# A change to a kernel

A Trainium2 kernel in raw Bass. Each change is traced through the code before it is run; then its result is given, and at the end why.

## The inputs

The reference program's inputs, by name, type and shape:

~~~text
x: float32 [8, 128, 128]
cond_8: float32 [8, 8]
L0_cond_W_base: float32 [128, 128]
L0_cond_b_base: float32 [128]
L0_cond_As: float32 [8, 16, 128]
L0_cond_Bs: float32 [8, 128, 16]
L0_ffn_router_w: float32 [8, 128]
L0_ffn_w1: float32 [8, 512, 128]
L0_ffn_b1: float32 [8, 512]
L0_ffn_w2: float32 [8, 128, 512]
L0_ffn_b2: float32 [8, 128]
L1_cond_W_up: float32 [8, 256, 128]
L1_cond_b_up: float32 [8, 256]
L1_cond_W_gate: float32 [8, 256, 128]
L1_cond_b_gate: float32 [8, 256]
L1_cond_W_down: float32 [8, 128, 256]
L1_cond_b_down: float32 [8, 128]
L1_ffn_Wg: float32 [128, 8]
L1_ffn_W1: float32 [8, 128, 512]
L1_ffn_b1: float32 [8, 512]
L1_ffn_W2: float32 [8, 512, 128]
L1_ffn_b2: float32 [8, 128]
~~~

## The kernel

This version passes the check below. Parts that the changes do not touch are left out, as marked.

~~~python
from contextlib import ExitStack
import numpy as np
import concourse.bass as bass
from concourse import mybir
P = 128
T, C = 1024, 128
NC = T // P
E = 8
R = 16
F = 512
NF = F // P
FW = F + NF
H = 256
K = 2
LORA_SCALE = 32.0 / R
RING = 4
WB_RING = 4
NB = K * T // P
NPAIR = NB + E - 1
CAP = 256
NH = CAP // P
ROW = C + E
PLANES = 6
NJ = P // E
DIGITS = [2.0 ** -(5 + 4 * s) for s in range(6)]
STEPS = len(DIGITS)
NEG = -3.0e38
F32 = mybir.dt.float32
BF16 = mybir.dt.bfloat16
I32 = mybir.dt.int32
I16 = mybir.dt.int16
U32 = mybir.dt.uint32
ALU = mybir.AluOpType
ACT = mybir.ActivationFunctionType
AX = mybir.AxisListType
_WIDTHS = [("ident", P), ("tri", P), ("iota", P), ("rev", E), ("pcol", 1), ("lt", NC * E), ("le", E),
           ("slotj", NPAIR), ("dval", K * NC), ("cval", NC), ("same", P), ("coarse", 2), ("steps", STEPS)]
_AT, _n = {}, 0
for _name, _w in _WIDTHS:
    _AT[_name] = (_n, _n + _w)
    _n += _w
CONSTS = _n
BO, RT, CR, WB, LA, BB = 0, P, P + E, P + 2 * E, 2 * P + 2 * E, 3 * P + 2 * E
FIRST = BB + 1
B2R, C2R, CNR = 0, E * C, 2 * E * C
ROWS = CNR + NC * E
WU, WG, WD, BU, BG, BD = 0, H, 2 * H, 3 * H, 3 * H + 2, 3 * H + 4
CW = 3 * H + 5
def constants():
    t = np.zeros((P, CONSTS), np.float32)
    p = np.arange(P)
    def put(name, v):
        a, b = _AT[name]
        t[:, a:b] = v
    put("ident", np.eye(P))
    put("tri", p[:, None] < p[None, :])
    put("iota", p[None, :])
    put("rev", E - np.arange(E)[None, :])
    put("pcol", p[:, None])
    held = np.arange(NC * E) % E
    _n = NC * E
    a, b = _AT["lt"]
    t[:_n, a:b] = held[:, None] < held[None, :]
    a, b = _AT["le"]
    t[:_n, a:b] = held[:, None] <= np.arange(E)[None, :]
    put("slotj", P * np.arange(NPAIR)[None, :] + p[:, None])
    k, c = np.meshgrid(np.arange(K), np.arange(NC), indexing="ij")
    put("dval", (P * c + T * k).reshape(1, -1))
    put("cval", P * np.arange(NC)[None, :])
    put("same", p[:, None] // NJ == p[None, :] // NJ)
    put("coarse", (p[:, None] % NJ + 1 + NJ * np.arange(2)[None, :]) * DIGITS[0])
    put("steps", (p[:, None] % NJ + 1) * np.array(DIGITS)[None, :])
    return t
def adaln_moe(nc, xT, x, first, second, rows, w1, w2, cond_w, gate_w, v1, c1, v2, consts, out):
    with ExitStack() as ctx:
        def sb(name, shape, dt=F32):
            return ctx.enter_context(nc.sbuf_tensor(name, shape, dt))
        def sem(name):
            return ctx.enter_context(nc.semaphore(name))
        rows0 = nc.dram_tensor("rows0", (T, C), F32).ap()
        rows1 = nc.dram_tensor("rows1", (T, ROW), F32).ap()
        picked = nc.dram_tensor("picked", (K * T, C), F32).ap()
        plane = [nc.dram_tensor(f"plane{e}", (T, C), F32).ap() for e in range(PLANES)]
        bank = [ctx.enter_context(nc.psum_tensor(f"bank{i}", [P, 512], F32)) for i in range(8)]
        xT_sb = sb("xT_sb", [P, T])
        x_sb = sb("x_sb", [P, NC, C])
        first_sb = sb("first_sb", [P, FIRST])
        bT_sb = first_sb[:, BO:BO + E * R]
        rt_sb = first_sb[:, RT:RT + E]
        cr_sb = first_sb[:, CR:CR + NC]
        wb_sb = first_sb[:, WB:WB + C]
# ... lines 92 to 105 left out
        crow = crow_sb[:].rearrange("p (b e) -> p b e", e=E)
        def const(name):
            a, b = _AT[name]
            return cst[:, a:b]
# ... lines 110 to 113 left out
        ones = sb("ones", [P, P], BF16)
        same = sb("same", [P, P], BF16)
        cr2 = sb("cr2", [P, NC])
        m1s = sb("m1s", [P, NC, E])
# ... lines 118 to 131 left out
        passed = sb("passed", [P, E])
        pairc = sb("pairc", [P, NPAIR, E])
        pairx = sb("pairx", [P, NPAIR])
        pairs_ = sb("pairs_", [P, NPAIR])
        paire = sb("paire", [P, NPAIR])
        pairm = sb("pairm", [P, NPAIR])
        exi = sb("exi", [1, NPAIR], I32)
        psel = sb("psel", [P, K, NC, E])
        posk = sb("posk", [P, K * NC], I16)
# ... lines 141 to 160 left out
        got = sb("got", [P, K, NC, C])
# ... lines 162 to 173 left out
        cexp = sb("cexp", [1, NC], I32)
        x1T = sb("x1T", [P, 2, P])
        su = sb("su", [P, 2, 2, P])
        hid = sb("hid", [P, 2, 2, P])
        dT = w_eff
        row = sb("row", [P, NC, ROW])
        sc = sb("sc", [P, NC, E])
        th = got[:, 0].rearrange("p c d -> p (c d)")
        scT = got[:, 1].rearrange("p c d -> p (c d)")
        reached = bsc[:].bitcast(BF16)[:, 0:T]
        count = sb("count", [P, 1])
        coarse_n = sb("coarse_n", [P, 2, NC])
        coarse_sum = sb("coarse_sum", [P, 2])
        coarse_enough = sb("coarse_enough", [P, 2], BF16)
        enough = sb("enough", [P, 1], BF16)
        tau = sb("tau", [P, 1])
        thr = sb("thr", [P, 1])
        ahead = sb("ahead", [P, 1])
        gteq = sb("gteq", [P, 2, NC * E], BF16)
        pe_ = sb("pe_", [P, NC, E])
        pg_ = sb("pg_", [P, NC, E])
        past = sb("past", [P, NC, E])
        posi = sb("posi", [P, NC * E], I16)
        half = sb("half", [P, NC * E], I16)
        loc1 = sb("loc1", [P, E, NC], I16)
        one1 = slot1h[:].rearrange("p s i -> p (s i)").rearrange("p (r s c) -> p r s c", r=2, c=NC)
        hlf1h = sb("hlf1h", [P, NC * E, NH], BF16)
        hlfv = sb("hlfv", [P, NC, E, 2, NH], BF16)
        idx1 = sb("idx1", [P, E * NH], I32)
        xg = sb("xg", [P, E * NH, ROW])
        xsT = xg[:].rearrange("p i r -> p (i r)")[:, 0:NB * P]
        xgT = sb("xgT", [P, 2, CAP])
        h1T = sb("h1T", [P, 2, NF, CAP])
        yb = sb("yb", [P, 2, NH, C])
        Y1_RING = NC // NH
        y1 = x_sb[:].rearrange("p (r h) c -> p r h c", h=NH)
        in_first, in_xT, in_const, in_second, in_w1, in_w2, in_x, in_cw = (sem(n) for n in (
            "in_first", "in_xT", "in_const", "in_second", "in_w1", "in_w2", "in_x", "in_cw"))
        in_gw, in_v, in_crow, in_b2, in_c2b = sem("in_gw"), sem("in_v"), sem("in_crow"), sem("in_b2"), sem("in_c2b")
        in_w1_late, in_w2_late = sem("in_w1_late"), sem("in_w2_late")
        dve = sem("dve_steps")
        consts_ready = sem("consts_ready")
        cexp_ready = sem("cexp_ready")
        cr2_ready, m1_ready, m1s_ready, g_ready, gmat_ready, logits = (sem(n) for n in (
            "cr2_ready", "m1_ready", "m1s_ready", "g_ready", "gmat_ready", "logits"))
        bsc_ready, w_summed, w_eff_ready, cols_ready = (sem(n) for n in (
            "bsc_ready", "w_summed", "w_eff_ready", "cols_ready"))
        hlf1h_ready, hlfv_ready = sem("hlf1h_ready"), [sem("hlfv_ready_0"), sem("hlfv_ready_1")]
        blk1h_ready, blkv_ready = sem("blk1h_ready"), [sem("blkv_ready_0"), sem("blkv_ready_1")]
        projected, c_tok_ready, rows0_written = sem("projected"), sem("c_tok_ready"), sem("rows0_written")
        mask_ready, prefix, onehots, slots = (sem(n) for n in ("mask_ready", "prefix", "onehots", "slots"))
        idx_ready, exi_ready, shift_ready, exp_ready = (sem(n) for n in (
            "idx_ready", "exi_ready", "shift_ready", "exp_ready"))
        held_in, held_ready, sidx_ready, pairm_ready, y0_cleared, yt_ready = (sem(n) for n in (
            "held_in", "held_ready", "sidx_ready", "pairm_ready", "y0_cleared", "yt_ready"))
        gathered = [sem(f"gathered_{q}") for q in range(RING)]
        x_turned, xsT_ready, w1_now_ready, h_ready, hT_ready, y_ready, y_kept, scattered, xa_ready = (
            sem(n) for n in ("x_turned", "xsT_ready", "w1_now_ready", "h_ready", "hT_ready",
                             "y_ready", "y_kept", "scattered", "xa_ready"))
        PIECES = [(0, 1), (1, 2), (2, 4), (4, NC)]
        got_in = [sem(f"got_in_{h}") for h in range(len(PIECES))]
        x1_ready, x1_turned, x1T_ready, upgate, silu_ready, hid_ready, down, dT_ready = (sem(n) for n in (
            "x1_ready", "x1_turned", "x1T_ready", "upgate", "silu_ready", "hid_ready", "down", "dT_ready"))
        d_turned, row_ready, logits1, tanh_ready, scT_ready, s_turned, sc_ready, rows1_written = (sem(n) for n in (
            "d_turned", "row_ready", "logits1", "tanh_ready", "scT_ready", "s_turned", "sc_ready", "rows1_written"))
        enough_ready, counted, tau_ready, tau_spread, gteq_ready, prefix1, onehot1, slots1, idx1_ready = (sem(n) for n in (
            "enough_ready", "counted", "tau_ready", "tau_spread", "gteq_ready", "prefix1", "onehot1", "slots1", "idx1_ready"))
        gathered1 = [sem(f"gathered1_{e}") for e in range(E)]
        added = [sem(f"added_{e}") for e in range(E)]
        xg_turned, xgT_ready, h1_ready, h1T_ready, y1_ready, y1_kept, y1_sent = (sem(n) for n in (
            "xg_turned", "xgT_ready", "h1_ready", "h1T_ready", "y1_ready", "y1_kept", "y1_sent"))
        zero_ready, zeroed, out_ready, out_done = sem("zero_ready"), sem("zeroed"), sem("out_ready"), sem("out_done")
        part_in = [sem(f"part_in_{e}") for e in range(PLANES)]
        iota_ready, spread_ready, summed = sem("iota_ready"), sem("spread_ready"), sem("summed")
        W1_EARLY, W2_EARLY = 5, 4
        AHEAD = 4
        GATHERS_AHEAD = 5
        block = ctx.enter_context(nc.Block())
        @block.sync
        def _(sp):
            def load(dst, src, s):
                sp.dma_start(dst, src).then_inc(s, 16)
            load(first_sb[:], first, in_first)
            load(xT_sb[:], xT, in_xT)
            load(cst[:], consts, in_const)
            load(b_sb[:], second, in_second)
# ... lines 260 to 268 left out
            def load_cond(b):
                e = sp.value_load(cexp[0:1, b:b + 1], min_val=0, max_val=E - 1)
                load(cw_sb[:, b], cond_w[bass.ds(e, 1)].rearrange("o p w -> (o p) w"), in_cw)
# ... lines 272 to 290 left out
            for e in range(PLANES):
                load(plane[e].rearrange("(p r) d -> p (r d)", p=P), zero, zeroed)
            sp.wait_ge(row_ready, NC)
            sp.wait_ge(sc_ready, 2)
            load(rows1.rearrange("(c p) d -> p c d", p=P), row[:], rows1_written)
# ... lines 296 to 303 left out
        def _(pool):
            pool.wait_ge(idx_ready, 1)
            pool.wait_ge(rows0_written, 32)
            def rows_at(idx, i):
                return bass.IndirectOffsetOnAxis(ap=idx[:, i:i + 1].bitcast(U32), axis=0)
            def gather(b):
                if b >= RING:
                    pool.wait_ge(x_turned, b - RING + 1)
                pool.indirect_dma_start(out=xs[:, b % RING], out_offset=None, in_=rows0,
                                        in_offset=rows_at(gidx, b)).then_inc(gathered[b % RING], 16)
            def scatter(b):
                pool.wait_ge(y_kept, min(b + E, NPAIR))
                pool.indirect_dma_start(out=picked, out_offset=rows_at(sidx, b), in_=y0[:, b],
                                        in_offset=None).then_inc(scattered, 16)
            LAG = 13
            for b in range(NB):
# ... lines 320 to 330 left out
            def gather1(e):
                pool.wait_ge(idx1_ready, e + 1)
                for h in range(NH):
                    i = e * NH + h
                    pool.indirect_dma_start(out=xg[:, i], out_offset=None, in_=rows1,
                                            in_offset=rows_at(idx1, i)).then_inc(gathered1[e], 16)
            def add(e):
                for h in range(NH):
                    pool.wait_ge(y1_kept, NH * e + h + 1)
                    i = e * NH + h
                    pool.indirect_dma_start(out=plane[e], out_offset=rows_at(idx1, i), in_=y1[:, e % Y1_RING, h],
                                            in_offset=None).then_inc(added[e], 16)
            pool.wait_ge(hlf1h_ready, 1)
            pool.tensor_tensor(hlfv[:, :, :, 1], hlf1h[:].rearrange("p (c e) h -> p c e h", e=E),
                               const("cval").unsqueeze(2).unsqueeze(3).to_broadcast([P, NC, E, NH]), ALU.mult).then_inc(hlfv_ready[1], 1)
            pool.wait_ge(rows1_written, 16)
            for e in range(GATHERS_AHEAD):
# ... lines 348 to 354 left out
        def _(pe):
            ident = const("ident")
            def keep_warm(out_bank, n):
                for _ in range(n):
                    pe.matmul(out_bank[:], ones[:], ones[:].unsqueeze(1).to_broadcast([P, 4, P]), start=True, stop=True)
# ... lines 360 to 378 left out
            def sum_weights(g):
                pe.wait_ge(bsc_ready, 4 * g + 4)
                pe.matmul(bank[2 + g][:], a_sb, bsc[:, 512 * g:512 * g + 512], start=False, stop=True).then_inc(w_summed, 1)
            def project(g):
                pe.wait_ge(w_eff_ready, g + 1)
                for c in range(4 * g, 4 * g + 4):
                    mm = pe.matmul(bank[5 + g][:, P * (c % 4):P * (c % 4) + P], xT_sb[:, P * c:P * c + P],
                                   w_eff[:, P * c:P * c + P], start=True, stop=True)
                mm.then_inc(projected, 1)
            def running_counts(out_ap, m, width, last=True):
                pe.matmul(out_ap[:, 0:NC * width], tri[:], m[:, 0:NC * width], start=True, stop=False)
                for d in range(1, NC):
                    pe.matmul(out_ap[:, d * width:NC * width], ones[:], m[:, 0:(NC - d) * width],
                              start=False, stop=last and d == NC - 1)
# ... lines 393 to 413 left out
            def turn_x(b):
                pe.wait_ge(gathered[b % RING], 16 * (b // RING) + 16)
                if b >= 2:
                    pe.wait_ge(xsT_ready, b - 1)
                pe.transpose(bank[b % 2][:, 0:P], xs[:, b % RING], ident).then_inc(x_turned, 1)
            expert = {}
            def load_expert(j):
                expert[j] = pe.value_load(exi[0:1, j:j + 1], min_val=max(0, j - NB + 1), max_val=min(j, E - 1))
            def up(j):
                pe.wait_ge(w1_now_ready, j + 1)
                pe.wait_ge(xsT_ready, min(j, NB - 1) + 1)
                if j >= 2:
                    pe.wait_ge(hT_ready, j - 1)
                e = expert[j]
                for f in range(NF):
                    mm = pe.matmul(bank[2 + j % 2][:, P * f:P * f + P], w1_now[:, j % WB_RING, P * f:P * f + P],
                                   xsT[:, bass.ds((j - e) * P, P)], start=True, stop=True)
                mm.then_inc(h_ready, 1)
            def down0(j):
                e = expert[j]
                pe.wait_ge(hT_ready, j + 1)
                if j >= 2:
                    pe.wait_ge(yt_ready, j - 1)
                for f in range(NF):
                    mm = pe.matmul(bank[6 + j % 2][:, 0:C], hT[:, j % 2, P * f:P * f + P],
                                   w2_sb[:, bass.ds(e * (NF * C) + f * C, C)], start=(f == 0), stop=(f == NF - 1))
                mm.then_inc(y_ready, 1)
            pe.wait_ge(exi_ready, 1)
            load_expert(0)
            for j in range(NPAIR + 2):
                if j < NB:
                    turn_x(j)
                if 0 <= j - 1 < NPAIR:
                    up(j - 1)
                    if j < NPAIR:
                        load_expert(j)
                if j == 2:
                    pe.wait_ge(in_w2, 16)
                if j == 2 + W2_EARLY:
                    pe.wait_ge(in_w2_late, 16)
                if 0 <= j - 2 < NPAIR:
                    down0(j - 2)
            keep_warm(bank[0], 26)
            pe.wait_ge(in_cw, 16 * NC)
            def turn_x1(b):
                pe.wait_ge(x1_ready, b + 1)
                if b >= 1:
                    pe.wait_ge(x1T_ready, b)
                pe.transpose(bank[0][:, 0:P], x1[:, b], ident).then_inc(x1_turned, 1)
            def up_gate(b):
                pe.wait_ge(x1T_ready, b + 1)
                if b >= 2:
                    pe.wait_ge(hid_ready, b - 1)
                for m in range(4):
                    mm = pe.matmul(bank[2 + b % 2][:, P * m:P * m + P], cw_sb[:, b, P * m:P * m + P], x1T[:, b % 2],
                                   start=True, stop=True)
                mm.then_inc(upgate, 1)
            def down1(b):
                pe.wait_ge(hid_ready, b + 1)
                if b >= 2:
                    pe.wait_ge(dT_ready, b - 1)
                for h in range(2):
                    mm = pe.matmul(bank[4 + b % 2][:, 0:P], cw_sb[:, b, WD + P * h:WD + P * h + P],
                                   hid[:, b % 2, h], start=(h == 0), stop=(h == 1))
                mm.then_inc(down, 1)
            def turn_d(b):
                pe.wait_ge(dT_ready, b + 1)
                if b >= 1:
                    pe.wait_ge(row_ready, b)
                pe.transpose(bank[6][:, 0:P], dT[:, P * b:P * b + P], ident).then_inc(d_turned, 1)
                if b >= 2:
                    pe.wait_ge(tanh_ready, b - 1)
                pe.matmul(bank[(7, 1)[b % 2]][:, 0:P], gw_sb[:], dT[:, P * b:P * b + P],
                          start=True, stop=True).then_inc(logits1, 1)
            pe.wait_ge(in_gw, 32)
            for b in range(NC + 3):
                if b < NC:
                    turn_x1(b)
                if b == 0:
                    keep_warm(bank[7], 3)
                if 0 <= b - 1 < NC:
                    up_gate(b - 1)
                if 0 <= b - 2 < NC:
                    down1(b - 2)
                if 0 <= b - 3 < NC:
                    turn_d(b - 3)
            for c in range(NC):
                pe.wait_ge(scT_ready, c + 1)
                mm = pe.transpose(bank[2 + c // 4][:, P * (c % 4):P * (c % 4) + P], scT[:, P * c:P * c + P], ident)
                if c % 4 == 3:
                    mm.then_inc(s_turned, 1)
            pe.wait_ge(enough_ready, 1)
            for i in range(2):
                mm = pe.matmul(bank[4][:, 0:1], same[:], coarse_enough[:, i:i + 1], start=(i == 0), stop=(i == 1))
            mm.then_inc(counted, 1)
            for s in range(1, STEPS):
                pe.wait_ge(enough_ready, s + 1)
                pe.matmul(bank[4][:, 0:1], same[:], enough[:], start=True, stop=True).then_inc(counted, 1)
            pe.wait_ge(tau_ready, 1)
            pe.transpose(bank[5][:, 0:P], tau[:].to_broadcast([P, P]), ident).then_inc(tau_spread, 1)
            pe.wait_ge(gteq_ready, 1)
            running_counts(bank[2][:, 0:NC * E], gteq[:, 0], E)
            for d in range(NC):
                pe.matmul(bank[3][:, 0:NC * E], ones[:], gteq[:, 0, d * E:(d + 1) * E].unsqueeze(1).to_broadcast([P, NC, E]),
# ... lines 518 to 521 left out
            def find_slots(e):
                pe.wait_ge(onehot1, e + 1)
                if e:
                    pe.wait_ge(idx1_ready, e)
                for c in range(NC):
                    mm = pe.matmul(bank[1][:, 0:2 * NH], one1[:, e % 2, :, c],
                                   hlfv[:, c, e].rearrange("p v h -> p (v h)"), start=(c == 0), stop=(c == NC - 1))
                mm.then_inc(slots1, 1)
            def turn_xg(e):
                pe.wait_ge(gathered1[e], 16 * NH)
                if e >= 1:
                    pe.wait_ge(xgT_ready, e)
                for h in range(NH):
                    mm = pe.transpose(bank[0][:, P * h:P * h + P], xg[:, e * NH + h, 0:C], ident)
                mm.then_inc(xg_turned, 1)
            def up1(e, h):
                pe.wait_ge(xgT_ready, e + 1)
                u = 2 * e + h
                if u >= 3:
                    pe.wait_ge(h1T_ready, 2 * (u - 3) + 2)
                for f in range(2):
                    fc = 2 * h + f
                    mm = pe.matmul(bank[2 + u % 3][:, CAP * f:CAP * f + CAP], v1_sb[:, e, P * fc:P * fc + P],
                                   xgT[:, e % 2], start=True, stop=True)
                mm.then_inc(h1_ready, 1)
            def down_e(e):
                pe.wait_ge(h1T_ready, 4 * (e + 1))
                for h in range(NH):
                    if e >= 1:
                        pe.wait_ge(y1_ready, NH * (e - 1) + h + 1)
                    for f in range(NF):
                        mm = pe.matmul(bank[6 + h][:, 0:C], h1T[:, e % 2, f, P * h:P * h + P],
                                       v2_sb[:, e, f], start=(f == 0), stop=(f == NF - 1))
                    mm.then_inc(y1_sent, 1)
            def spread_out(e):
                for h in range(NH):
                    n = (e - PLANES) * NH + h
                    pe.wait_ge(spread_ready, n + 1)
                    pe.wait_ge(y1_kept, NH * e + h + 1)
                    for c in range(NC):
                        mm = pe.matmul(bank[(1, 5)[c // 4]][:, P * (c % 4):P * (c % 4) + P], spread1h[n][:, P * c:P * c + P],
                                       y1[:, e % Y1_RING, h], start=(n == 0 and c % 4 == 0), stop=(n == (E - PLANES) * NH - 1 and c % 4 == 3))
                        if n == (E - PLANES) * NH - 1 and c % 4 == 3:
                            mm.then_inc(summed, 1)
# ... lines 566 to 595 left out
        def _(act):
            act.wait_ge(in_second, 16)
            act.wait_ge(cr2_ready, 1)
            for c in range(NC):
                act.activation(bsc[:, C * c:C * c + C], b_sb[:], ACT.Identity, scale=cr2[:, c:c + 1]).then_inc(bsc_ready, 1)
            act.wait_ge(in_const, 16)
            act.activation(cols0, const("iota").unsqueeze(2).to_broadcast([P, P, K * NC]), ACT.Copy).then_inc(cols_ready, 1)
            for g in range(2):
                act.wait_ge(w_summed, g + 1)
                act.activation(w_eff[:, 512 * g:512 * g + 512], bank[2 + g][:], ACT.Copy).then_inc(w_eff_ready, 1)
            def take_c(g):
                act.wait_ge(projected, g + 1)
                act.activation(c_tok[:, 4 * g:4 * g + 4].rearrange("p c d -> p (c d)"), bank[5 + g][:], ACT.Copy).then_inc(c_tok_ready, 1)
            take_c(0)
            act.wait_ge(blk1h_ready, 1)
            act.activation(blkv[:, :, 0], blk1h[:], ACT.Identity, scale=const("pcol")).then_inc(blkv_ready[0], 1)
            take_c(1)
            act.wait_ge(shift_ready, 1)
            act.activation(expd[:], shifted[:], ACT.Exp).then_inc(exp_ready, 1)
            act.activation(den[:], dif2[:], ACT.Exp).then_inc(exp_ready, 1)
            act.activation(scrap[:], bb_sb, ACT.Silu)
            act.activation(cols1, const("iota").unsqueeze(2).to_broadcast([P, P, K * NC]), ACT.Copy).then_inc(cols_ready, 1)
            def take_x(b):
                act.wait_ge(x_turned, b + 1)
                act.activation(xsT[:, P * b:P * b + P], bank[b % 2][:, 0:P], ACT.Identity, bias=bb_sb).then_inc(xsT_ready, 1)
            def take_h(j):
                act.wait_ge(h_ready, j + 1)
                if j >= 2:
                    act.wait_ge(y_ready, j - 1)
                for f in range(NF):
                    ins = act.activation(hT[:, j % 2, P * f:P * f + P], bank[2 + j % 2][:, P * f:P * f + P], ACT.Relu,
                                         bias=w1_now[:, j % WB_RING, F + f:F + f + 1])
                ins.then_inc(hT_ready, 1)
            for j in range(NPAIR + 1):
                if j < NB:
                    take_x(j)
                if 0 <= j - 1 < NPAIR:
                    take_h(j - 1)
            act.wait_ge(scattered, NB * 16)
            for h, (c0, c1_) in enumerate(PIECES):
                act.dma_start(got[:, 1, c0:c1_], picked.rearrange("(k c p) d -> k p c d", p=P, k=K)[1, :, c0:c1_]).then_inc(got_in[h], 16)
            def take_x1(b):
                act.wait_ge(x1_turned, b + 1)
                if b >= 2:
                    act.wait_ge(upgate, b - 1)
                act.activation(x1T[:, b % 2], bank[0][:, 0:P], ACT.Copy).then_inc(x1T_ready, 1)
            def silu(b):
                act.wait_ge(upgate, b + 1)
                if b >= 2:
                    act.wait_ge(hid_ready, b - 1)
                for h in range(2):
                    ins = act.activation(su[:, b % 2, h], bank[2 + b % 2][:, P * h:P * h + P], ACT.Silu,
                                         bias=cw_sb[:, b, BU + h:BU + h + 1])
                ins.then_inc(silu_ready, 1)
            def take_d(b):
                act.wait_ge(down, b + 1)
                act.activation(dT[:, P * b:P * b + P], bank[4 + b % 2][:, 0:P], ACT.Identity,
                               bias=cw_sb[:, b, BD:BD + 1]).then_inc(dT_ready, 1)
            def take_row(b):
                act.wait_ge(d_turned, b + 1)
                act.activation(row[:, b, 0:C], bank[6][:, 0:P], ACT.Copy).then_inc(row_ready, 1)
            def squash(b):
                act.wait_ge(logits1, b + 1)
                act.activation(th[:, P * b:P * b + P], bank[(7, 1)[b % 2]][:, 0:P], ACT.Tanh, scale=0.5).then_inc(tanh_ready, 1)
            for b in range(NC + 3):
                if b < NC:
                    take_x1(b)
                if 0 <= b - 1 < NC:
                    silu(b - 1)
                if 0 <= b - 2 < NC:
                    take_d(b - 2)
                if 0 <= b - 3 < NC:
                    take_row(b - 3)
                    squash(b - 3)
            for g in range(2):
                act.wait_ge(s_turned, g + 1)
                first_of_each = bank[2 + g][:].rearrange("p (c e j) -> p c e j", c=4, j=NJ)[:, :, :, 0]
                act.activation(sc[:, 4 * g:4 * g + 4], first_of_each, ACT.Copy)
                act.activation(row[:, 4 * g:4 * g + 4, C:ROW], first_of_each, ACT.Copy).then_inc(sc_ready, 1)
            act.activation(scrap[:], bb_sb, ACT.Gelu)
            act.wait_ge(hlf1h_ready, 1)
            act.activation(hlfv[:, :, :, 0].rearrange("p c e h -> p (c e) h"), hlf1h[:], ACT.Identity,
                           scale=const("pcol")).then_inc(hlfv_ready[0], 1)
            def take_xg(e):
                act.wait_ge(xg_turned, e + 1)
                if e >= 2:
                    act.wait_ge(h1_ready, 2 * (e - 1))
                act.activation(xgT[:, e % 2], bank[0][:, 0:CAP], ACT.Copy).then_inc(xgT_ready, 1)
            def gelu(e, h):
                if e >= 2:
                    act.wait_ge(y1_sent, NH * (e - 1))
                act.wait_ge(h1_ready, 2 * e + h + 1)
                for f in range(2):
                    fc = 2 * h + f
                    act.activation(h1T[:, e % 2, fc], bank[2 + (2 * e + h) % 3][:, CAP * f:CAP * f + CAP],
                                   ACT.Gelu, bias=c1_sb[:, e * NF + fc:e * NF + fc + 1]).then_inc(h1T_ready, 1)
            take_xg(0)
            gelu(0, 0)
# ... lines 694 to 704 left out
        def _(v):
            done = [0]
            def link(ins):
                done[0] = done[0] + 1
                ins.then_inc(dve, 1)
                v.wait_ge(dve, done[0])
            def bc(ap, dim, n):
                return ap.unsqueeze(dim).to_broadcast([*ap.shape[:dim], n, *ap.shape[dim:]])
            def int_sum(out_ap, in_ap):
                with nc.allow_low_precision(reason="integers, exact in float32"):
                    return v.tensor_reduce(out_ap, in_ap, AX.X, ALU.add)
            v.memset(ones[:], 1.0).then_inc(consts_ready, 1)
            v.wait_ge(in_first, 16)
            v.tensor_scalar(cr2[:], cr_sb, LORA_SCALE, None, ALU.mult).then_inc(cr2_ready, 1)
            v.wait_ge(cr2_ready, 1)
            v.wait_ge(m1_ready, 1)
            v.tensor_tensor(m1s[:], bc(bank[0][:, 0:E], 1, NC), bc(cr2[:], 2, E), ALU.mult).then_inc(m1s_ready, 1)
            v.wait_ge(g_ready, 1)
            v.tensor_copy(gmat[:].rearrange("p v b e -> p (v b e)"), bank[1][:, 0:2 * NC * E]).then_inc(gmat_ready, 1)
            v.wait_ge(in_const, 16)
            v.tensor_copy(tri[:], const("tri"))
            v.tensor_copy(same[:], const("same"))
            v.memset(tau[:], 0.0)
            v.tensor_copy(iota[:], const("iota"))
            v.tensor_copy(ltle[:], cst[:, _AT["lt"][0]:_AT["le"][1]])
            v.wait_ge(gmat_ready, 1)
            v.wait_ge(logits, 1)
            link(v.tensor_tensor(lg[:].rearrange("p c e -> p (c e)"), bank[4][:, 0:NC * E],
                                 gmat[:, 1].rearrange("p c e -> p (c e)"), ALU.add))
            for k in range(K):
                src = (lg, lg2)[k]
                link(v.tensor_reduce(top[:, k], src[:], AX.X, ALU.max))
                link(v.tensor_tensor(eq[:], src[:], bc(top[:, k], 2, E), ALU.is_equal))
                link(v.tensor_tensor(eq[:], eq[:], bc(const("rev"), 1, NC), ALU.mult))
                link(v.tensor_reduce(mr[:], eq[:], AX.X, ALU.max))
                link(v.tensor_tensor(sel[:, k], eq[:], bc(mr[:], 2, E), ALU.is_equal))
                if k == 0:
                    link(v.scalar_tensor_tensor(lg2[:], sel[:, 0], NEG, lg[:], ALU.mult, ALU.add))
            v.tensor_tensor(mask[:], sel[:, 0], sel[:, 1], ALU.add).then_inc(mask_ready, 1)
            v.wait_ge(held_in, 1)
            v.tensor_copy(held[0:NC * E], bank[0][0:NC * E, 0:1]).then_inc(held_ready, 1)
            v.tensor_tensor(dif2[:], top[:, 1], top[:, 0], ALU.subtract)
            v.tensor_tensor(shifted[:], lg[:], bc(top[:, 0], 2, E), ALU.subtract).then_inc(shift_ready, 1)
            v.wait_ge(prefix, 1)
            pos = bank[7][:, 0:NC * E].rearrange("p (c e) -> p c e", e=E)
            link(v.tensor_tensor(psel[:], sel[:], bc(pos, 1, K), ALU.mult))
            link(int_sum(posk[:], psel[:].rearrange("p k c e -> p (k c) e")))
            v.tensor_scalar(blk[:], posk[:], 7, None, ALU.logical_shift_right)
            link(v.tensor_scalar(loc[:], posk[:], P - 1, None, ALU.bitwise_and))
            v.tensor_tensor(blk1h[:], bc(iota[:, 0:NB], 1, K * NC), bc(blk[:], 2, NB), ALU.is_equal).then_inc(blk1h_ready, 1)
            v.wait_ge(blk1h_ready, 1)
            v.tensor_tensor(blkv[:, :, 1], blk1h[:], bc(const("dval"), 2, NB), ALU.mult).then_inc(blkv_ready[1], 1)
            v.wait_ge(cols_ready, 1)
            for k in range(K):
                v.tensor_tensor(slot1h[:, :, NC * k:NC * k + NC], cols0[:, :, NC * k:NC * k + NC],
                                bc(loc[:, NC * k:NC * k + NC], 1, P), ALU.is_equal).then_inc(onehots, 1)
            link(v.tensor_copy(cinc[:], bank[0][:, 0:E]))
            link(v.tensor_scalar(cl[:], cinc[:], float(K * T - 1), None, ALU.min))
            link(v.tensor_scalar(cb[:], cl[:], 7, None, ALU.logical_shift_right))
            link(v.tensor_tensor(passed[:], cb[:], const("iota")[:, 0:E], ALU.add))
            v.wait_ge(slots, 1)
            int_sum(sidx[:], bank[1][:, 0:2 * NB].rearrange("p (v b) -> p b v", v=2)).then_inc(sidx_ready, 1)
            v.wait_ge(sidx_ready, 1)
            v.tensor_scalar(gidx[:], sidx[:], T - 1, None, ALU.bitwise_and).then_inc(idx_ready, 1)
            link(v.tensor_tensor(pairc[:], bc(passed[:], 1, NPAIR), bc(const("iota")[:, 0:NPAIR], 2, E), ALU.is_lt))
            link(v.tensor_reduce(pairx[:], pairc[:], AX.X, ALU.add))
            v.tensor_copy(exi[:], pairx[0:1]).then_inc(exi_ready, 1)
            expert = {}
            def load_expert(j):
                expert[j] = v.value_load(exi[0:1, j:j + 1], min_val=max(0, j - NB + 1), max_val=min(j, E - 1))
            def take_w1(j):
                e = expert[j]
                if j == W1_EARLY:
                    v.wait_ge(in_w1_late, 16)
                if j >= WB_RING:
                    v.wait_ge(hT_ready, j - WB_RING + 1)
                v.tensor_copy(w1_now[:, j % WB_RING], w1_sb[:, bass.ds(e * FW, FW)]).then_inc(w1_now_ready, 1)
# ... lines 782 to 787 left out
            v.memset(y0[:, 0:NB], 0.0).then_inc(y0_cleared, 1)
            link(v.scalar_tensor_tensor(pairs_[:], pairx[:], float(-P), const("slotj"), ALU.mult, ALU.add))
            link(v.tensor_tensor(pairc[:], bc(cinc[:], 1, NPAIR), bc(pairs_[:], 2, E), ALU.is_le))
            link(v.tensor_reduce(paire[:], pairc[:], AX.X, ALU.add))
            v.tensor_tensor(pairm[:], paire[:], pairx[:], ALU.is_equal).then_inc(pairm_ready, 1)
            v.wait_ge(in_crow, 16)
            link(v.tensor_reduce(cmax[:], crow, AX.X, ALU.max))
            link(v.tensor_tensor(carg[:], crow, bc(cmax[:], 2, E), ALU.is_equal))
            link(v.tensor_tensor(carg[:], carg[:], bc(const("rev")[0:1], 1, NC), ALU.mult))
            link(v.tensor_reduce(cmax[:], carg[:], AX.X, ALU.max))
            v.tensor_scalar(cexp[:], cmax[:], -1.0, float(E), ALU.mult, ALU.add).then_inc(cexp_ready, 1)
            def keep(j):
                e = expert[j]
                v.wait_ge(y_ready, j + 1)
                v.tensor_tensor(yt[:, j % 2], bank[6 + j % 2][:, 0:C], b2_sb[:, bass.ds(e * C, C)],
                                ALU.add).then_inc(yt_ready, 1)
                v.wait_ge(yt_ready, j + 1)
                if j:
                    v.wait_ge(y_kept, j)
                at_b = y0[:, bass.ds(j - e, 1)].rearrange("p o c -> p (o c)")
                v.scalar_tensor_tensor(at_b, yt[:, j % 2], pairm[:, j:j + 1], at_b, ALU.mult, ALU.add).then_inc(y_kept, 1)
            v.wait_ge(in_b2, 16)
            v.wait_ge(y0_cleared, 1)
            v.wait_ge(pairm_ready, 1)
            for j in range(NPAIR):
                n = j + WB_RING - 1
                if n < NPAIR:
                    take_w1(n)
                if n + 1 < NPAIR:
                    load_expert(n + 1)
                keep(j)
            v.wait_ge(exp_ready, 2)
            link(v.tensor_reduce(zsum[:], expd[:], AX.X, ALU.add))
            link(v.scalar_tensor_tensor(den2[:], zsum[:], 1e-9, den[:], ALU.mult, ALU.add))
            link(v.tensor_scalar(den2[:], den2[:], 1.0, None, ALU.add))
            link(v.reciprocal(wt[:, 0], den2[:]))
            link(v.tensor_tensor(wt[:, 1], wt[:, 0], den[:], ALU.mult))
            v.wait_ge(in_x, 16)
            def add_first(c):
                for h, (c0, c1_) in enumerate(PIECES):
                    if c == c0:
                        v.wait_ge(got_in[h], 32)
                v.scalar_tensor_tensor(xa[:, c], got[:, 0, c], wt[:, 0, c:c + 1], x_sb[:, c], ALU.mult, ALU.add).then_inc(xa_ready, 1)
            def add_second(c):
                v.wait_ge(xa_ready, c + 1)
                v.scalar_tensor_tensor(x1[:, c], got[:, 1, c], wt[:, 1, c:c + 1], xa[:, c], ALU.mult, ALU.add).then_inc(x1_ready, 1)
            def gate_up(b):
                v.wait_ge(silu_ready, b + 1)
                if b >= 2:
                    v.wait_ge(down, b - 1)
                for h in range(2):
                    ins = v.scalar_tensor_tensor(hid[:, b % 2, h], bank[2 + b % 2][:, P * (2 + h):P * (3 + h)],
                                                 cw_sb[:, b, BG + h:BG + h + 1], su[:, b % 2, h], ALU.add, ALU.mult)
                ins.then_inc(hid_ready, 1)
            def score_batch(b):
                v.wait_ge(tanh_ready, b + 1)
                now = scT[:, P * b:P * b + P]
                v.tensor_scalar(now, th[:, P * b:P * b + P], 1.0, 0.5, ALU.add, ALU.mult).then_inc(scT_ready, 1)
                v.wait_ge(scT_ready, b + 1)
                for i in range(2):
                    v.tensor_scalar(reached[:, P * i:P * i + P], now, const("coarse")[:, i:i + 1], None, ALU.is_ge, ALU.add,
                                    accum_out=coarse_n[:, i, b:b + 1]).then_inc(dve, 1)
                done[0] += 2
                if b == NC - 1:
                    v.wait_ge(dve, done[0])
            v.wait_ge(in_cw, 16 * NC)
            add_first(0)
            add_second(0)
            add_first(1)
            add_second(1)
            for b in range(NC):
                for c in {0: (2,), 1: (3,), 2: (4, 5), 3: (6, 7)}.get(b, ()):
                    add_first(c)
                    add_second(c)
                gate_up(b)
                if b >= 3:
                    score_batch(b - 3)
            for b in range(NC - 3, NC):
                score_batch(b)
            steps = const("steps")
            link(v.tensor_reduce(coarse_sum[:], coarse_n[:], AX.X, ALU.add))
            v.tensor_scalar(coarse_enough[:], coarse_sum[:], float(CAP), None, ALU.is_ge).then_inc(enough_ready, 1)
            v.wait_ge(cols_ready, 2)
            for s in range(STEPS):
                if s:
                    link(v.tensor_scalar(reached, scT, thr[:], None, ALU.is_ge, ALU.add, accum_out=count[:]))
                    v.tensor_scalar(enough[:], count[:], float(CAP), None, ALU.is_ge).then_inc(enough_ready, 1)
                early = s + 2 < STEPS
                if early:
                    link(v.tensor_tensor(ahead[:], tau[:], steps[:, s + 1:s + 2], ALU.add))
                v.wait_ge(counted, s + 1)
                if early:
                    v.scalar_tensor_tensor(thr[:], bank[4][:, 0:1], DIGITS[s], ahead[:], ALU.mult, ALU.add)
                ins = v.scalar_tensor_tensor(tau[:], bank[4][:, 0:1], DIGITS[s], tau[:], ALU.mult, ALU.add)
                if s + 1 < STEPS:
                    link(ins)
                if s + 2 == STEPS:
                    link(v.tensor_tensor(thr[:], tau[:], steps[:, s + 1:s + 2], ALU.add))
            ins.then_inc(tau_ready, 1)
            v.wait_ge(tau_spread, 1)
            v.wait_ge(sc_ready, 2)
            tau_all = bank[5][:, 0:P].rearrange("p (e j) -> p e j", j=NJ)[:, :, 0]
            gt = gteq[:, 0].rearrange("p (c e) -> p c e", e=E)
            at = gteq[:, 1].rearrange("p (c e) -> p c e", e=E)
            v.tensor_tensor(gt, sc[:], bc(tau_all, 1, NC), ALU.is_gt)
            ins = v.tensor_tensor(at, sc[:], bc(tau_all, 1, NC), ALU.is_equal)
            ins.then_inc(gteq_ready, 1)
            v.wait_ge(gteq_ready, 1)
            link(v.tensor_tensor(pg_[:], gt, at, ALU.add))
            link(v.tensor_scalar(past[:], pg_[:], -float(T), float(T), ALU.mult, ALU.add))
            v.wait_ge(prefix1, 1)
            link(v.tensor_tensor(pg_[:], bank[2][:, 0:NC * E].rearrange("p (c e) -> p c e", e=E), gt, ALU.mult))
            v.tensor_tensor(pg_[:], pg_[:], past[:], ALU.add)
            link(v.tensor_tensor(pe_[:], bank[3][:, 0:NC * E].rearrange("p (c e) -> p c e", e=E), at, ALU.mult))
            link(v.tensor_tensor(posi[:].rearrange("p (c e) -> p c e", e=E), pg_[:], pe_[:], ALU.add))
            v.tensor_scalar(half[:], posi[:], 7, None, ALU.logical_shift_right)
            link(v.tensor_scalar(loc1[:].rearrange("p e c -> p c e"), posi[:].rearrange("p (c e) -> p c e", e=E), P - 1, None,
                                 ALU.bitwise_and))
            v.tensor_tensor(hlf1h[:], bc(iota[:, 0:NH], 1, NC * E), bc(half[:], 2, NH), ALU.is_equal).then_inc(hlf1h_ready, 1)
            def place(e):
                if e >= 2:
                    v.wait_ge(slots1, e - 1)
                v.tensor_tensor(one1[:, e % 2], cols1[:, :, 0:NC], bc(loc1[:, e], 1, P),
                                ALU.is_equal).then_inc(onehot1, 1)
            def index(e):
                v.wait_ge(slots1, e + 1)
                int_sum(idx1[:, NH * e:NH * e + NH],
                        bank[1][:, 0:2 * NH].rearrange("p (v h) -> p h v", v=2)).then_inc(idx1_ready, 1)
            def spread_rows():
                v.wait_ge(idx1_ready, E)
                v.wait_ge(iota_ready, 1)
                link(v.tensor_copy(idx1f[:], idx1[:, PLANES * NH:E * NH]))
                for n in range((E - PLANES) * NH):
                    v.tensor_scalar(spread1h[n], iota_t, idx1f[:, n:n + 1], None, ALU.is_equal).then_inc(spread_ready, 1)
            def score(e, h):
                v.wait_ge(y1_sent, NH * e + h + 1)
                if Y1_RING <= e:
                    v.wait_ge(added[e - Y1_RING], 16 * NH)
                v.tensor_tensor(yb[:, e % 2, h], bank[6 + h][:, 0:C], c2b_sb[:, e], ALU.add).then_inc(y1_ready, 1)
                v.wait_ge(y1_ready, NH * e + h + 1)
                v.tensor_scalar(y1[:, e % Y1_RING, h], yb[:, e % 2, h], xg[:, e * NH + h, C + e:C + e + 1], None,
                                ALU.mult).then_inc(y1_kept, 1)
            acc = x1[:].rearrange("p c d -> p (c d)")
            def take_part(e):
                v.wait_ge(part_in[e], 16)
                link(v.tensor_tensor(acc, acc, part[e], ALU.add))
# ... lines 934 to 953 left out
def kernel(x, cond_8, L0_cond_W_base, L0_cond_b_base, L0_cond_As, L0_cond_Bs, L0_ffn_router_w, L0_ffn_w1,
# ... lines 955 to 966 left out
        a(L1_cond_b_down).reshape(E, P, 1)], axis=2)
# ... lines 968 to 989 left out
    for name in ("xT", "x", "first", "second", "rows", "w1", "w2", "cond_w", "gate_w", "v1", "c1", "v2", "consts"):
# ... lines 991 to 993 left out
        args.append(nc.dram_tensor(f"in_{name}", v.shape, mybir.dt.from_np(v.dtype), kind="ExternalInput").ap())
    args.append(nc.dram_tensor("out_x", (T, C), F32, kind="ExternalOutput").ap())
# ... lines 996 to 999 left out
~~~

## The check

Each version is built for the chip and then run in the instruction-level simulator with its race detector on. The run must end, and the outputs must be finite and agree with the reference within bounds. A version can fail by a data race, a semaphore race, a deadlock, NaN or inf, wrong values, a read of memory that it has not written, or a refusal by the build. The simulator fills memory that was never written with NaN and refuses most reads of bytes that still belong to an earlier tile.

## Change 1, to the kernel above

~~~diff
--- before.py
+++ after.py
@@ -34,7 +34,7 @@
 ACT = mybir.ActivationFunctionType
 AX = mybir.AxisListType
 _WIDTHS = [("ident", P), ("tri", P), ("iota", P), ("rev", E), ("pcol", 1), ("lt", NC * E), ("le", E),
-           ("slotj", NPAIR), ("dval", K * NC), ("cval", NC), ("same", P), ("coarse", 2), ("steps", STEPS)]
+           ("slotj", NPAIR), ("dval", K * NC), ("cval", NC), ("same", P), ("coarse", 2), ("steps", STEPS), ("below", STEPS)]
 _AT, _n = {}, 0
 for _name, _w in _WIDTHS:
     _AT[_name] = (_n, _n + _w)
@@ -70,6 +70,7 @@
     put("same", p[:, None] // NJ == p[None, :] // NJ)
     put("coarse", (p[:, None] % NJ + 1 + NJ * np.arange(2)[None, :]) * DIGITS[0])
     put("steps", (p[:, None] % NJ + 1) * np.array(DIGITS)[None, :])
+    put("below", DIGITS[-1] / 2 - (p[:, None] % NJ + 1) * np.array(DIGITS)[None, :])
     return t
 def adaln_moe(nc, xT, x, first, second, rows, w1, w2, cond_w, gate_w, v1, c1, v2, consts, out):
     with ExitStack() as ctx:
@@ -189,6 +190,11 @@
         tau = sb("tau", [P, 1])
         thr = sb("thr", [P, 1])
         ahead = sb("ahead", [P, 1])
+        below = sb("below", [P, 1])
+        found = sb("found", [P, 1])
+        signs = sb("signs", [P, 1])
+        SHARE = 2 * CAP
+        rest = th
         gteq = sb("gteq", [P, 2, NC * E], BF16)
         pe_ = sb("pe_", [P, NC, E])
         pg_ = sb("pg_", [P, NC, E])
@@ -238,6 +244,8 @@
             "d_turned", "row_ready", "logits1", "tanh_ready", "scT_ready", "s_turned", "sc_ready", "rows1_written"))
         enough_ready, counted, tau_ready, tau_spread, gteq_ready, prefix1, onehot1, slots1, idx1_ready = (sem(n) for n in (
             "enough_ready", "counted", "tau_ready", "tau_spread", "gteq_ready", "prefix1", "onehot1", "slots1", "idx1_ready"))
+        first_tau, rest_ready, below_ready, signs_counted = (sem(n) for n in (
+            "first_tau", "rest_ready", "below_ready", "signs_counted"))
         gathered1 = [sem(f"gathered1_{e}") for e in range(E)]
         added = [sem(f"added_{e}") for e in range(E)]
         xg_turned, xgT_ready, h1_ready, h1T_ready, y1_ready, y1_kept, y1_sent = (sem(n) for n in (
@@ -478,13 +486,13 @@
                 mm.then_inc(down, 1)
             def turn_d(b):
                 pe.wait_ge(dT_ready, b + 1)
-                if b >= 1:
-                    pe.wait_ge(row_ready, b)
-                pe.transpose(bank[6][:, 0:P], dT[:, P * b:P * b + P], ident).then_inc(d_turned, 1)
                 if b >= 2:
                     pe.wait_ge(tanh_ready, b - 1)
                 pe.matmul(bank[(7, 1)[b % 2]][:, 0:P], gw_sb[:], dT[:, P * b:P * b + P],
                           start=True, stop=True).then_inc(logits1, 1)
+                if b >= 1:
+                    pe.wait_ge(row_ready, b)
+                pe.transpose(bank[6][:, 0:P], dT[:, P * b:P * b + P], ident).then_inc(d_turned, 1)
             pe.wait_ge(in_gw, 32)
             for b in range(NC + 3):
                 if b < NC:
@@ -493,10 +501,10 @@
                     keep_warm(bank[7], 3)
                 if 0 <= b - 1 < NC:
                     up_gate(b - 1)
+                if 0 <= b - 3 < NC:
+                    turn_d(b - 3)
                 if 0 <= b - 2 < NC:
                     down1(b - 2)
-                if 0 <= b - 3 < NC:
-                    turn_d(b - 3)
             for c in range(NC):
                 pe.wait_ge(scT_ready, c + 1)
                 mm = pe.transpose(bank[2 + c // 4][:, P * (c % 4):P * (c % 4) + P], scT[:, P * c:P * c + P], ident)
@@ -662,16 +670,23 @@
                     take_x1(b)
                 if 0 <= b - 1 < NC:
                     silu(b - 1)
+                if 0 <= b - 3 < NC:
+                    squash(b - 3)
                 if 0 <= b - 2 < NC:
                     take_d(b - 2)
                 if 0 <= b - 3 < NC:
                     take_row(b - 3)
-                    squash(b - 3)
             for g in range(2):
                 act.wait_ge(s_turned, g + 1)
                 first_of_each = bank[2 + g][:].rearrange("p (c e j) -> p c e j", c=4, j=NJ)[:, :, :, 0]
                 act.activation(sc[:, 4 * g:4 * g + 4], first_of_each, ACT.Copy)
                 act.activation(row[:, 4 * g:4 * g + 4, C:ROW], first_of_each, ACT.Copy).then_inc(sc_ready, 1)
+            act.wait_ge(first_tau, 1)
+            act.activation(rest, scT, ACT.Identity, bias=tau[:], scale=-1.0).then_inc(rest_ready, 1)
+            for s in range(2, STEPS):
+                act.wait_ge(below_ready, s - 1)
+                act.activation(reached[:, 0:SHARE], rest[:, 0:SHARE], ACT.Sign, bias=below[:], scale=-1.0,
+                               accum_out=signs[:]).then_inc(signs_counted, 1)
             act.activation(scrap[:], bb_sb, ACT.Gelu)
             act.wait_ge(hlf1h_ready, 1)
             act.activation(hlfv[:, :, :, 0].rearrange("p c e h -> p (c e) h"), hlf1h[:], ACT.Identity,
@@ -724,7 +739,6 @@
             v.wait_ge(in_const, 16)
             v.tensor_copy(tri[:], const("tri"))
             v.tensor_copy(same[:], const("same"))
-            v.memset(tau[:], 0.0)
             v.tensor_copy(iota[:], const("iota"))
             v.tensor_copy(ltle[:], cst[:, _AT["lt"][0]:_AT["le"][1]])
             v.wait_ge(gmat_ready, 1)
@@ -860,30 +874,41 @@
                     add_first(c)
                     add_second(c)
                 gate_up(b)
-                if b >= 3:
-                    score_batch(b - 3)
-            for b in range(NC - 3, NC):
+                if b >= 2:
+                    score_batch(b - 2)
+            for b in range(NC - 2, NC):
                 score_batch(b)
             steps = const("steps")
             link(v.tensor_reduce(coarse_sum[:], coarse_n[:], AX.X, ALU.add))
             v.tensor_scalar(coarse_enough[:], coarse_sum[:], float(CAP), None, ALU.is_ge).then_inc(enough_ready, 1)
             v.wait_ge(cols_ready, 2)
-            for s in range(STEPS):
-                if s:
-                    link(v.tensor_scalar(reached, scT, thr[:], None, ALU.is_ge, ALU.add, accum_out=count[:]))
-                    v.tensor_scalar(enough[:], count[:], float(CAP), None, ALU.is_ge).then_inc(enough_ready, 1)
-                early = s + 2 < STEPS
-                if early:
-                    link(v.tensor_tensor(ahead[:], tau[:], steps[:, s + 1:s + 2], ALU.add))
-                v.wait_ge(counted, s + 1)
-                if early:
-                    v.scalar_tensor_tensor(thr[:], bank[4][:, 0:1], DIGITS[s], ahead[:], ALU.mult, ALU.add)
-                ins = v.scalar_tensor_tensor(tau[:], bank[4][:, 0:1], DIGITS[s], tau[:], ALU.mult, ALU.add)
+            v.wait_ge(counted, 1)
+            link(v.scalar_tensor_tensor(thr[:], bank[4][:, 0:1], DIGITS[0], steps[:, 1:2], ALU.mult, ALU.add))
+            v.tensor_scalar(tau[:], bank[4][:, 0:1], DIGITS[0], None, ALU.mult).then_inc(first_tau, 1)
+            link(v.tensor_scalar(reached, scT, thr[:], None, ALU.is_ge, ALU.add, accum_out=count[:]))
+            v.tensor_scalar(enough[:], count[:], float(CAP), None, ALU.is_ge).then_inc(enough_ready, 1)
+            for s in range(2, STEPS):
+                v.wait_ge(counted, s)
+                from_here = const("below")[:, 2:3] if s == 2 else ahead[:]
+                v.scalar_tensor_tensor(below[:], bank[4][:, 0:1], -DIGITS[s - 1], from_here, ALU.mult, ALU.add).then_inc(below_ready, 1)
+                v.wait_ge(below_ready, s - 1)
+                v.wait_ge(rest_ready, 1)
+                v.tensor_scalar(reached[:, SHARE:T], rest[:, SHARE:T], below[:], None, ALU.is_lt, ALU.add,
+                                accum_out=count[:]).then_inc(dve, 1)
+                if s == 2:
+                    v.tensor_scalar(found[:], bank[4][:, 0:1], -DIGITS[s - 1], None, ALU.mult).then_inc(dve, 1)
+                else:
+                    v.scalar_tensor_tensor(found[:], bank[4][:, 0:1], -DIGITS[s - 1], found[:], ALU.mult, ALU.add).then_inc(dve, 1)
+                done[0] += 2
+                v.wait_ge(dve, done[0])
+                v.wait_ge(signs_counted, s - 1)
+                v.scalar_tensor_tensor(enough[:], count[:], -2.0, signs[:], ALU.mult, ALU.is_le).then_inc(enough_ready, 1)
                 if s + 1 < STEPS:
-                    link(ins)
-                if s + 2 == STEPS:
-                    link(v.tensor_tensor(thr[:], tau[:], steps[:, s + 1:s + 2], ALU.add))
-            ins.then_inc(tau_ready, 1)
+                    link(v.tensor_tensor(ahead[:], found[:], const("below")[:, s + 1:s + 2], ALU.add))
+                else:
+                    link(v.tensor_tensor(ahead[:], tau[:], found[:], ALU.subtract))
+            v.wait_ge(counted, STEPS)
+            v.scalar_tensor_tensor(tau[:], bank[4][:, 0:1], DIGITS[STEPS - 1], ahead[:], ALU.mult, ALU.add).then_inc(tau_ready, 1)
             v.wait_ge(tau_spread, 1)
             v.wait_ge(sc_ready, 2)
             tau_all = bank[5][:, 0:P].rearrange("p (e j) -> p e j", j=NJ)[:, :, 0]
~~~

### Trace

1. The diff, hunk by hunk.
 - Constants: `_WIDTHS` gains "below" (6 columns), filled by `put`.
 - Buffers: `below`, `found`, `signs` are new [P,1] tiles, and `rest = th` aliases got[:,0].
 - Semaphores: `first_tau`, `rest_ready`, `below_ready`, `signs_counted`.
 - PE: in `turn_d` the logits matmul (bank 7 or 1) precedes the transpose (bank 6); `turn_d(b-3)` precedes `down1(b-2)`.
 - ACT: `squash(b-3)` precedes `take_d(b-2)`; after the sc copies come one Identity into `rest` and four Sign passes over reached[:,0:512].
 - DVE: `v.memset(tau[:], 0.0)` goes; `score_batch` moves one trip earlier; the search loop is rewritten, still on bank 4, with `enough_ready` and `counted`.

2. Constants and space. The value is DIGITS[-1]/2 minus [P,1]*[6], a [P,6] block, matching width 6. The code that places names sets `CONSTS` after all widths, so it grows to include them. Growth is 24 bytes in the table and three 4-byte columns per partition. The total cannot be formed from the printed lines. Listing the semaphores suggests that four more fit.

3. Does the reordering of PE and ACT make a cycle? Trip b=3: PE runs turn_x1(3), up_gate(2), turn_d(0), down1(1). turn_d(0) waits `dT_ready` 1, from take_d(0) in ACT trip 2, fed by down1(0) in PE trip 2. ACT trip 3 runs take_x1(3), silu(2), squash(0), take_d(1), take_row(0). squash(0) needs `logits1` 1, issued before down1(1); take_d(1) needs `down` 2, issued next. Middle trip b=6: turn_d(3) waits dT_ready 4 (ACT trip 5), tanh_ready 2, then row_ready 3 (take_row(2), ACT trip 5). All lie in earlier ACT trips. Last trip b=10: turn_d(7) waits dT_ready 8, tanh_ready 6, row_ready 7, all from trips up to 9. No cycle between these two.

4. Does DVE close one? At its trip 2 it runs score_batch(0), needing squash(0) in ACT trip 3, hence PE trip 3. That trip needs x1_ready 4, and block 3 was added at DVE trip 1. It also needs silu(2) and hid_ready up to 2, already past. down1(1) needs hid_ready 2, given by gate_up(1). At trip 5, score_batch(3) needs squash(3) in ACT trip 6 and PE turn_x1(6), whose x1 was added at trip 3. gate_up(5) precedes it and needs silu(5), also ACT trip 6, before squash(3). At trip 7, score_batch(5) needs ACT trip 8, after silu(7). The tail runs score_batch(6) and (7). Each batch runs once, and `b == NC - 1` still waits the last dve count.

5. Are the reordered banks safe? Logits for b waits tanh_ready b-1, so the same-parity bank, last filled by b-2, has been read. Transpose b waits row_ready b, so bank 6 is read. down1(b) still waits dT_ready b-1 for bank 4 or 5. The later scT transposes rewrite banks 2 and 3 only after PE passed hid_ready 8 in down1(7), which covers gate_up(7) and the silu reads. Ordered.

6. Does `squash` or `rest` hit live `got` data? squash(b) writes got[:,0,b], reached through x1_turned and so after add_first(b). `rest` is written after first_tau; DVE has by then waited each scT_ready, so its reads of th are over, and scT is complete. The lines at 162 to 173, 348 to 354 and 566 to 595 are partly left out; whether something there aliases th or bsc is not visible.

7. tau without the memset: the first write is `v.tensor_scalar(tau[:], bank[4][:, 0:1], DIGITS[0], None, ALU.mult).then_inc(first_tau, 1)`, after counted 1. ACT reads it only after first_tau. The next DVE read is the final `ahead`, after many dve waits on younger instructions of that FIFO. The final tau write follows `rest_ready`, so ACT's read is finished. Closed.

8. Semaphore counts by hand. enough_ready: coarse gives 1, s=1 gives 2, s=2..5 give 3..6. PE's first matmul pair waits 1, then s+1 = 2..6. counted reaches 1..6; DVE waits 1, then s = 2..5, then STEPS = 6. below_ready and signs_counted run 1..4 at s-1. ACT's last wait is below_ready 4, given at s=5. Each bank 4 reader of the search on DVE before the final `tau` (`thr`, the first `tau`, `below`, `found`) precedes the enough_ready increment on which the next PE write waits; `found` is covered by `v.wait_ge(dve, done[0])` as well. ACT reaches `first_tau` after sc copies whose s_turned PE issues before waiting enough_ready, so no loop forms.

9. Reuse inside the loop. below: overwritten at s+1 after DVE waited signs_counted, so ACT has read it. count and signs: the `enough` instruction reads them, and its enough_ready leads through PE to counted, which DVE waits before the next writes; ACT waits below_ready later still. enough: PE's read ends at counted. ahead: read by the below instruction, whose below_ready is waited before the link rewrites it. found: incremented on dve with `done[0] += 2` and waited. reached: ACT takes columns 0:512, DVE 512:1024; the full-width s=1 pass was linked. No two accesses are left unordered.

10. Are the new operands legal? Each scalar_tensor_tensor has one PSUM input at most, the other in SBUF; all start at partition 0. Sign is a listed cheap function in the Trainium skill on ScalarE, which also gives ACTIVATE bias, scale and an accumulator output. signs and count are float32; enough stays BF16 with a 0 or 1.

11. Is the arithmetic the same search? rest = tau1 - score. At s=2, below = -D1*c + D5/2 - step*D2, so `rest < below` means score > tau1 + D1*c + step*D2 - 2^-26. ACT takes the sign of below - rest, the same test. Scores are (tanh+1)*0.5: tanh+1 has spacing no finer than 2^-24 here, so scores are multiples of 2^-25. Thus the half digit turns > into >= and the sign is never 0. Could rounding spoil it? Near the threshold |rest| is below about 2^-5 and below carries bits down to 2^-26, about 21 bits, exact. Larger rest values may round but lie far away.

12. Split count: signs = 2*pos - 512, so `-2*count <= signs` means pos + count >= 256 = CAP. Right. s=3: ahead = found + below[3], then minus D2*c. s=5 ends with found = -(D1c+D2c+D3c+D4c); ahead = tau - found; the final adds D5*c. All six digits appear once, matching the old tau, and equality with sc still finds ties exactly.

13. No fault was found in the printed lines. The riskiest new access is ACT's write of `rest` over th together with its shared use of reached; first_tau and rest_ready close the first, below_ready and signs_counted the second. The unseen alias lines and Sign's accumulator in the simulator leave a small doubt. A pass is expected.

Verdict before the run: it passes the check (chance of passing: 85 in 100).

### Result

The version failed with a data race.

~~~text
RaceCondition: Single-core race (core 0)
READ(got) without proper synchronization with prior op WRITE(got) which is Activation instruction #183, but this READ is only synchronized with Activation instructions through #177.
Prior Instruction I-2715 : ACT Activation wait:S[first_tau]>=1 out=[dt.float32@got_set:[[2048, 128], [1, 1024]]] in=[dt.float32@got_set+1024:[[2048, 128], [1, 1024]], dt.float32@tau_set:[[1, 128], [1, 1]], -1, 0] func=ActivationFunctionType.Identity  update:S[rest_ready]++1
Current Instruction I-2717 : ACT Activation wait:S[below_ready]>=1 out=[dt.bfloat16@bsc_set:[[2048, 128], [1, 512]], dt.float32@signs_set:[[1, 128], [1, 1]]] in=[dt.float32@got_set:[[2048, 128], [1, 512]], dt.float32@below_set:[[1, 128], [1, 1]], -1, 0] func=ActivationFunctionType.Sign  update:S[signs_counted]++1
~~~

## Trying a fix

The message sets ACT's first Sign pass, I-2717, reading `got`, against ACT's Identity, I-2715, writing it; `rest` is `th`, which is got[:, 0]. Activation #183 is the write; the read is synchronized only through #177. Its wait is `below_ready` 1, which DVE gives before its own `v.wait_ge(rest_ready, 1)`, so that count does not follow the Identity's completion. Only DVE waits for `rest_ready`. ACT's program order is no completion wait between the two. The change's new `act.activation(reached[:, 0:SHARE], rest[:, 0:SHARE], ...)` set this off; steps 9 and 13 missed it. ACT must wait for `rest_ready` 1 before the first Sign. Before the loop once suffices. Moving DVE's wait above `below` would also order it, but only indirectly. Later Sign passes' `reached` and `signs` writes are ordered through `signs_counted` and `below_ready`.

~~~diff
--- before.py
+++ after.py
@@ -684,4 +684,5 @@
             act.wait_ge(first_tau, 1)
             act.activation(rest, scT, ACT.Identity, bias=tau[:], scale=-1.0).then_inc(rest_ready, 1)
+            act.wait_ge(rest_ready, 1)
             for s in range(2, STEPS):
                 act.wait_ge(below_ready, s - 1)
~~~

The wait makes every Sign pass follow the completed write of `rest`. The Identity itself supplies the count and needs only `first_tau`, so no cycle arises; `rest_ready` is raised once, so no later increment can race with the wait. No buffer or semaphore is added. What remains is a fault that the race hid, in Sign's accumulator, the split count or an alias on a left-out line. The counts and the exact arithmetic recheck cleanly, so a pass is likely. Chance of passing: 86 in 100.

The patched version passed the check.

The run confirms that the wait removes the race and that no second fault appears in this check; the patched version was not run on a chip. The patch cures the fault. It gives up any overlap of the Identity with the start of the first Sign pass and keeps the whole change. Placing DVE's `v.wait_ge(rest_ready, 1)` before its first `below_ready` increment would be another place; no run tested that.

## Why change 1 failed

The deciding rule is that issue order on one engine does not make a read after a write safe; the reader needs a wait that follows the write's completion, or an explicit drain between the two. The Trainium skill's VectorE page supports it: DVE reads were measured stale, as was a ScalarE accumulator output used as the next `scale`. Before the change ACT had no `rest`, and the search ran on DVE, where `link` waited for the `thr` write before it was read.

Whether a chip would be harmed is unclear. That page measures stale tails of a DVE write, while the Sign starts at the head of a 1024-column ACT write.

The trace in hindsight. Step 9 went wrong. It walked `below`, `count`, `signs`, `enough`, `ahead`, `found` and `reached`, never `rest`, yet ended "No two accesses are left unordered". Step 13 then named ACT's write of `rest` among the riskiest accesses and said "first_tau and rest_ready close the first". `first_tau` orders earlier work before the write; `rest_ready` did nothing for ACT's own first read.

Step 6 considered `rest` only against earlier users of `got`. Step 8 listed `below_ready` as 1 to 4 but did not ask what its first increment implies; from s=3 on, the increment follows DVE's wait for `rest_ready`, so only the s=2 pass was exposed. Step 10 misquotes the ScalarE page: the cheap functions named there are relu, copy, identity and abs, and sign is listed under a 1 ULP budget. This had no part in the failure. The patched version passed with the counts of steps 8 and 12 unchanged.

To carry over. When a change makes one engine write a buffer and read it back in a later instruction, look for a wait on that same engine that follows the write's completion, or an explicit drain between the two. A semaphore returned by another engine counts only if that particular increment is ordered after the write's completion, directly or through a chain of waits, the first trip included.
